# A change to a kernel

A Trainium2 kernel in raw Bass. Each change is traced through the code before it is run; then its result is given, and at the end why.

## The inputs

The reference program's inputs, by name, type and shape:

~~~text
x: float32 [16, 512, 128]
adj: float32 [512, 512]
L0_gnn_Wg0: float32 [128, 128]
L0_gnn_bg0: float32 [128]
L0_gnn_Wg1: float32 [128, 128]
L0_gnn_bg1: float32 [128]
L0_gnn_Wih: float32 [4, 512, 128]
L0_gnn_Whh: float32 [4, 512, 128]
L0_gnn_bih: float32 [4, 512]
L0_gnn_bhh: float32 [4, 512]
L1_gnn_alpha_train: float32 [512]
L1_gnn_w: float32 [128, 128]
L1_gnn_d: float32 [128]
L1_gnn_fc_in_w: float32 [128, 128]
L1_gnn_fc_in_b: float32 [128]
L2_gnn_W1: float32 [128, 128]
L2_gnn_b1: float32 [128]
L2_gnn_W2: float32 [128, 128]
L2_gnn_b2: float32 [128]
L3_gnn_W_lin: float32 [128, 128]
L3_gnn_W_val: float32 [128, 128]
L3_gnn_a: float32 [4, 32]
L3_gnn_W_out: float32 [128, 128]
L3_gnn_src: int32 [256]
L3_gnn_dst: int32 [256]
~~~

## The kernel

This version passes the check below. Parts that the changes do not touch are left out, as marked.

~~~python
from contextlib import ExitStack
from math import comb
import concourse.bass as bass
from concourse import mybir
F32 = mybir.dt.float32
I32 = mybir.dt.int32
ALU = mybir.AluOpType
ACT = mybir.ActivationFunctionType
AX = mybir.AxisListType
ds = bass.ds
P = 128
N = 512
C = N // P
B = 16
D = 128
TINY = 1e-30
HOUSE = N - 2
class Link:
    def __init__(self, eng, sem, lag=0):
        self.eng, self.sem, self.lag, self.n = eng, sem, lag, 0
    def __call__(self, ins):
        self.n += 1
        ins.then_inc(self.sem, 1)
        if self.n > self.lag:
            self.eng.wait_ge(self.sem, self.n - self.lag)
    def start(self, ins):
        self.n += 1
        ins.then_inc(self.sem, 1)
    def wait(self, back=0):
        self.eng.wait_ge(self.sem, self.n - back)
    def flush(self):
        self.eng.wait_ge(self.sem, self.n)
    def now(self, ins):
        self.n += 1
        ins.then_inc(self.sem, 1)
        self.flush()
    def restart(self):
        self.eng.sem_clear(self.sem)
        self.n = 0
def magnitude(dve, out, x):
    return dve.scalar_tensor_tensor(out=out, in0=x, scalar=-1.0, in1=x, op0=ALU.mult, op1=ALU.max)
def take(eng, sem, n=1):
    eng.wait_ge(sem, n)
    eng.sem_inc(sem, -n)
def allocators(nc, ctx):
    def sb(name, shape, dt=F32):
        return ctx.enter_context(nc.sbuf_tensor(name, shape, dt))
    def ps(name, shape, dt=F32):
        return ctx.enter_context(nc.psum_tensor(name, shape, dt))
    def sem(name):
        return ctx.enter_context(nc.semaphore(name))
    return sb, ps, sem
def laplacian(nc, k, adj, x, ins):
    with ExitStack() as ctx:
# ... lines 55 to 71 left out
        def _(sp):
# ... lines 73 to 75 left out
            def get(to, name, view):
                sp.dma_start(to, view(ins[name])).then_inc(k.weights_loaded, 16)
# ... lines 78 to 91 left out
            for i, name in enumerate(("L0_gnn_bg0", "L0_gnn_bg1", "L2_gnn_b2")):
                get(k.rows[:, i, :], name, lambda w: w.rearrange("(o r) -> o r", o=1))
            get(k.alpha[:], "L1_gnn_alpha_train", lambda w: w.rearrange("(o n) -> o n", o=1).broadcast_to([P, N]))
            for i, name in enumerate(("L3_gnn_src", "L3_gnn_dst")):
                get(k.edge_row[:, i, :], name, lambda w: w.rearrange("(o e) -> o e", o=1).broadcast_to([P, E]))
        @block.gpsimd
        def _(pool):
            link = Link(pool, pool_link)
            link(pool.memset(k.ones[:], 1.0))
            pool.affine_select(out=k.ident[:], in_=k.ones[:], compare_op=ALU.is_equal, fill=0.0, base=0,
                               pattern=[[-1, P]], channel_multiplier=1).then_inc(consts, 1)
            pool.iota(k.iota[:], pattern=[[1, N]], base=0, channel_multiplier=0,
                      allow_small_or_imprecise_dtypes=True).then_inc(consts, 1)
            pool.iota(k.node[:], pattern=[[P, C]], base=0, channel_multiplier=1,
                      allow_small_or_imprecise_dtypes=True).then_inc(consts, 1)
# ... lines 107 to 122 left out
        def _(act):
            act.wait_ge(deg_ready, 1)
            act.activation(sums[:, 5, :], sums[:, 4, :], ACT.Sqrt).then_inc(root_ready, 1)
        @block.vector
        def _(dve):
# ... lines 128 to 130 left out
            dve.wait_ge(consts, 3)
            link(dve.tensor_reduce(rows, k.adj[:], AX.X, ALU.add))
            for c in range(C):
                link(dve.tensor_tensor(dsel[:, c, :], k.adj[:, c, c * P:(c + 1) * P], k.ident[:], ALU.mult))
            link(dve.tensor_reduce(diag, dsel[:], AX.X, ALU.add))
            for c in range(C):
                dve.wait_ge(turn_ready, c + 1)
                dve.tensor_copy(k.adj_t[:, c, :], turned[:, c % 2, :]).then_inc(turn_used, 1)
            dve.wait_ge(turn_used, C)
            link(dve.tensor_reduce(cols, k.adj_t[:], AX.X, ALU.add))
            link(dve.tensor_tensor(deg, rows, cols, ALU.add))
            link(dve.tensor_tensor(deg, deg, diag, ALU.subtract))
# ... lines 143 to 146 left out
            dve.wait_ge(root_ready, 1)
            link(dve.reciprocal(inv, root))
            link(dve.tensor_tensor(inv, inv, deg, ALU.mult))
            link(dve.tensor_tensor(root, root, inv, ALU.add))
            link(dve.tensor_scalar(root, root, 0.5, None, ALU.mult))
            link(dve.reciprocal(inv, root))
            link(dve.tensor_tensor(inv, inv, good, ALU.mult))
            for c in range(C):
                dve.tensor_scalar(dsel[:, c, :], k.ident[:], inv[:, c:c + 1], None, ALU.mult).then_inc(diag_ready, 1)
            link(dve.tensor_tensor(k.neg[:], k.adj[:], k.adj_t[:], ALU.add))
            link(dve.tensor_scalar(tmp, good, -1.0, 1.0, ALU.mult, ALU.add))
            link(dve.tensor_scalar(inv, inv, 0.5, None, ALU.mult))
            dve.wait_ge(row_ready, 1)
            for c in range(C):
                link(dve.scalar_tensor_tensor(out=k.neg[:, c, :], in0=k.neg[:, c, :], scalar=inv[:, c:c + 1],
                                              in1=dinv_row[:], op0=ALU.mult, op1=ALU.mult))
            for c in range(C):
                here = k.neg[:, c, c * P:(c + 1) * P]
                link(dve.scalar_tensor_tensor(out=here, in0=k.ident[:], scalar=tmp[:, c:c + 1], in1=here,
                                              op0=ALU.mult, op1=ALU.add))
NB = 32
DELTA = 2.0 ** -50
HOSTS = range(3, 16)
WEIGHT_LOADS = 23
HALF = (slice(0, N // 2), slice(N // 2, N))
def tridiagonal(nc, k):
    with ExitStack() as ctx:
        sb, ps, sem = allocators(nc, ctx)
        BF16 = mybir.dt.bfloat16
        F16 = mybir.dt.float16
        PARTS = 3
        HALVES = 2
        A = sb("A", [P, C, N])
        parts = sb("A_parts", [P, HALVES, C, N], F16)
        row_size = sb("row_size", [P, C])
        scale = sb("scale", [P, 2], I32)
        largest = sb("largest", [P, 2])
        below = sb("below", [P, C, N])
        first = sb("first", [P, C, N])
        vwv = sb("vwv", [P, C, NB + 3, 4])
        x_parts = sb("x_parts", [P, C, PARTS], BF16)
        x_rest = sb("x_rest", [P, C])
        prod = sb("prod_x", [P, C, 2 * NB])
        xx = sb("xx", [P, 2, C])
        on_pairs = sb("x_on_pairs", [P, C, 2 * NB])
        on_pairs_sum = sb("x_on_pairs_sum", [P, 2 * NB + 4])
        ae_terms = sb("ae_terms", [P, C, 5])
        xx_sum = sb("xx_sum", [P, 2])
        prod_e = sb("prod_e", [P, C, 2 * NB + 1])
        corr_ae = sb("corr_ae", [P, 2, C])
        v_y_ae = sb("v_y_ae", [P, 2, C, PARTS + 1])
        y = sb("y", [P, C])
        vt_half = sb("vt_half", [P, C])
# ... lines 200 to 203 left out
        pp_sum = sb("pp_sum", [P, 2])
        sc = sb("sc", [P, 8])
        root = sb("root", [P, 1])
        tiny = sb("tiny", [P, 1])
# ... lines 208 to 224 left out
        graph_free = sem("graph_free")
        product = ps("product", [P, C, PARTS])
        totals = ps("totals", [P, 4])
        set_up = sem("set_up")
        dve_did = sem("tri_dve_did")
# ... lines 230 to 232 left out
        row_ready = sem("row_ready2")
        product_ready = sem("product_ready")
        dot_ready = sem("dot_ready")
        root_ready = sem("root_ready2")
        e_ready = sem("e_ready")
        column_ready = sem("column_ready")
        vt_ready = sem("vt_ready")
        half_ready = sem("half_ready")
        turned_ready = sem("turned_ready")
        sides_ready = sem("sides_ready")
        change_ready = sem("change_ready")
        cast_ready = sem("cast_ready")
        panel_kept = sem("panel_kept")
        pool_link = sem("tri_pool_link")
        scaled_ready = sem("x_scaled_ready")
        side_ready = sem("side_ready")
        x0_ready = sem("x0_ready")
        parts_ready = sem("x_parts_ready")
        newest_ready = sem("newest_ready")
        size_ready = sem("size_ready")
        largest_ready = sem("largest_ready")
        block = ctx.enter_context(nc.Block())
        q, q2, sgn, inv_nb, tau, k2, half_alpha = (sc[:, i:i + 1] for i in range(7))
        v1, v2 = totals[:, 0:1], totals[:, 1:2]
        panels = [(p, p * NB, min(NB, HOUSE - p * NB), p * NB // P) for p in range(N // NB)]
        pos = {}
        def window(c, start, steps):
            return vwv[:, c].rearrange("p j t -> p (j t)")[:, 8 + start:8 + start + 4 * steps]
        def norm_of(n):
            return totals[:, 2:4] if n >= 3 else change[:, 0, 0:2]
        @block.vector
        def _(dve):
            did = [0]
            def mark(ins, *name):
                did[0] += 1
                ins.then_inc(dve_did, 1)
                pos[name] = did[0]
            def after(*name):
                dve.wait_ge(dve_did, pos[name])
            def after_all():
                dve.wait_ge(dve_did, did[0])
            dve.wait_ge(set_up, 5)
            mark(dve.memset(vwv[:], 0.0), "clear")
            mark(dve.memset(v_y_ae[:], 0.0), "clear")
            mark(dve.tensor_reduce(row_size[:], k.neg[:], AX.X, ALU.add, apply_absolute_value=True), "row size")
            after("row size")
            dve.tensor_reduce(largest[:, 0:1], row_size[:], AX.X, ALU.max).then_inc(size_ready, 1)
            dve.wait_ge(largest_ready, 1)
            mark(dve.tensor_scalar(scale[:, 0:1], largest[:, 1:2].bitcast(I32), 0x7F800000, None, ALU.bitwise_and), "scale")
# ... lines 282 to 298 left out
            mark(dve.tensor_tensor(xx[:], vwv[:, :, 0, 1:3].rearrange("p c t -> p t c"),
                                   vwv[:, :, 0, 1].unsqueeze(1).broadcast_to([P, 2, C]), ALU.mult), "xx")
            mark(dve.tensor_tensor(x_rest[:], vwv[:, :, 0, 1], x_parts[:, :, 0], ALU.subtract), "x_rest")
            mark(dve.tensor_tensor(x_parts[:, :, 1], vwv[:, :, 0, 1], x_parts[:, :, 0], ALU.subtract), "x1")
            after("x1")
            mark(dve.tensor_tensor(x_parts[:, :, 2], x_rest[:], x_parts[:, :, 1], ALU.subtract), "x2", 0)
            mark(dve.tensor_reduce(xx_sum[:], xx[:], AX.X, ALU.add), "xx", 0)
            after_all()
            dve.sem_clear(dve_did)
            did[0] = 0
            dve.nop().then_inc(opened, 1)
            def split(p, c0):
                if c0 == C - 1:
                    return
                o = c0 * P
                n_casts = sum(C - pc0 for pp, _, _, pc0 in panels if pp < p and pc0 < C - 1)
                for i, r in enumerate(range(c0, C)):
                    dve.wait_ge(cast_ready, n_casts + i + 1)
                    mark(dve.tensor_tensor(parts[:, 1, r, o:N], A[:, r, o:N], parts[:, 0, r, o:N], ALU.subtract), "split", p)
            rows_made = [0]
            def step(j, row, c0, last):
                n = C - c0
                here, there = j % 2, 1 - j % 2
                new = min(j, 2)
                x, e = vwv[:, c0:C, here, 1], vwv[:, c0:C, here, 2]
                x_next, e_next = vwv[:, c0:C, there, 1], vwv[:, c0:C, there, 2]
                s, alpha = norm_of(n)[:, 0:1], norm_of(n)[:, 1:2]
                nb, h = off_panel[:, j:j + 1], tau_panel[:, j:j + 1]
                mask = below[:, c0:C, row + 1]
                corr, ae = corr_ae[:, 0, c0:C], corr_ae[:, 1, c0:C]
                w = vwv[:, c0:C, 2 + j, 1]
                def scaled(out, first_pair, count, by):
                    return dve.tensor_tensor(out.rearrange("p c (j t) -> p c j t", t=2),
                                             vwv[:, c0:C, 2 + first_pair:2 + first_pair + count, 0:2],
                                             by.rearrange("p (j t) -> p j t", t=2).unsqueeze(1).broadcast_to([P, n, count, 2]),
                                             ALU.mult)
                def pair_terms():
                    dve.wait_ge(coef_ready, row - row // NB)
                    mark(scaled(prod[:, c0:C, 0:2 * j], 0, j, coef[:, 0:2 * j]), "prod")
                dve.wait_ge(root_ready, row + 1)
                mark(dve.reciprocal(q, root[:]), "q")
                mark(dve.tensor_scalar(sgn, alpha, 0.0, 0.5, ALU.is_ge, ALU.subtract), "sgn")
                after("q")
                mark(dve.scalar_tensor_tensor(out=q2, in0=q, scalar=s, in1=root[:], op0=ALU.mult, op1=ALU.add), "q2")
                after("sgn")
                mark(dve.tensor_tensor(half_alpha, sgn, alpha, ALU.mult), "half_alpha")
                if j == 0:
                    dve.wait_ge(panel_kept, row // NB)
                    dve.wait_ge(column_ready, row + 1)
                    mark(dve.tensor_reduce(ae, prod_e[:, c0:C, 0:1], AX.X, ALU.add), "ae", row)
                elif n <= 2:
                    pair_terms()
                after("q2")
                mark(dve.tensor_tensor(nb, q2, sgn, ALU.mult), "nb")
                after("half_alpha")
                mark(dve.scalar_tensor_tensor(out=h, in0=q2, scalar=half_alpha, in1=s, op0=ALU.mult, op1=ALU.add), "h")
                if j and n > 2:
                    pair_terms()
                after("nb")
                mark(dve.scalar_tensor_tensor(out=v[:, c0:C], in0=e, scalar=nb, in1=x, op0=ALU.mult, op1=ALU.add), "v")
                if j:
                    mark(scaled(ae_terms[:, c0:C, 1:1 + 2 * new], j - new, new, coef[:, 2 * j:2 * j + 2 * new]), "ae_new")
                after("h")
                mark(dve.reciprocal(tau, h), "tau", row)
                dve.wait_ge(e_ready, row + 1)
                mark(dve.reciprocal(inv_nb, nb), "inv_nb", row)
                if j:
                    after("prod")
                    mark(dve.tensor_reduce(corr, prod[:, c0:C, 0:2 * j], AX.X, ALU.add), "corr")
                    after("ae_new")
                    mark(dve.tensor_reduce(ae, ae_terms[:, c0:C, 0:1 + 2 * new], AX.X, ALU.add), "ae", row)
                else:
                    mark(dve.memset(corr, 0.0), "corr")
                after("corr")
                if n > 1:
                    after("ae", row)
                    mark(dve.tensor_tensor(v_y_ae[:, :, c0:C, PARTS], corr_ae[:, :, c0:C],
                                           v[:, c0:C].unsqueeze(1).broadcast_to([P, 2, n]), ALU.mult), "v_corr_ae")
                    dve.wait_ge(product_ready, row + 1)
                    mark(dve.tensor_tensor(v_y_ae[:, 0, c0:C, 0:PARTS], product[:, c0:C, :],
                                           v[:, c0:C].unsqueeze(2).broadcast_to([P, n, PARTS]), ALU.mult), "v_y")
                    mark(dve.tensor_reduce(y[:, c0:C], product[:, c0:C, :], AX.X, ALU.add), "y_base")
                    after("v_y")
                    mark(dve.tensor_reduce(pp_sum[:], v_y_ae[:, :, c0:C, :].rearrange("p t c i -> p t (c i)"), AX.X, ALU.add),
                         "pp", row)
                else:
                    dve.wait_ge(product_ready, row + 1)
                    mark(dve.tensor_tensor(corr, product[:, c0, 0:1], corr, ALU.add), "pp", row)
                if n > 1:
                    after("y_base")
                    mark(dve.tensor_tensor(y[:, c0:C], y[:, c0:C], corr, ALU.add), "whole", row)
                    whole = y[:, c0:C]
                else:
                    whole = corr
                    pos["whole", row] = pos["pp", row]
                if not last and j >= 2:
                    rows_made[0] += 1
                    dve.wait_ge(row_ready, rows_made[0])
                    mark(scaled(prod_e[:, c0:C, 1:1 + 2 * (j - 1)], 0, j - 1, row_e[:, 0:2 * (j - 1)]), "prod_e", row + 1)
                after("whole", row)
                mark(dve.scalar_tensor_tensor(out=y_scaled[:, c0:C], in0=whole, scalar=inv_nb, in1=mask, op0=ALU.mult,
                                              op1=ALU.mult), "y_scaled")
                if not last:
                    dve.wait_ge(column_ready, row + 2)
                    if j >= 2:
                        after("prod_e", row + 1)
                    mark(dve.tensor_reduce(ae_terms[:, c0:C, 0], prod_e[:, c0:C, 0:1 + 2 * max(j - 1, 0)], AX.X, ALU.add),
                         "ae_old", row + 1)
                after("y_scaled")
# ... lines 408 to 414 left out
                dve.wait_ge(half_ready, row + 1)
                mark(dve.scalar_tensor_tensor(out=k2, in0=nb, scalar=v2, in1=v1, op0=ALU.mult, op1=ALU.add), "k2")
                if n >= 3:
                    after("x", row + 1)
                    mark(dve.tensor_tensor(xx[:, :, c0:C], vwv[:, c0:C, there, 1:3].rearrange("p c t -> p t c"),
                                           x_next.unsqueeze(1).broadcast_to([P, 2, n]), ALU.mult), "xx")
                    after("xx")
                    mark(dve.tensor_reduce(xx_sum[:], xx[:, :, c0:C], AX.X, ALU.add), "xx", row + 1)
                dve.wait_ge(side_ready, row + 1)
                after("k2")
                mark(dve.scalar_tensor_tensor(out=w, in0=vt_half[:, c0:C], scalar=k2, in1=side[:, c0:C], op0=ALU.mult,
                                              op1=ALU.subtract), "w", row)
                if not last:
                    after("w", row)
                    x_on_pairs = on_pairs[:, c0:C, 0:2 * j + 2] if n > 1 else on_pairs_sum[:, 0:2 * j + 2].unsqueeze(1)
                    mark(dve.tensor_tensor(x_on_pairs.rearrange("p c (j t) -> p c j t", t=2), vwv[:, c0:C, 2:3 + j, 1:3],
                                           x_next.unsqueeze(2).unsqueeze(3).broadcast_to([P, n, j + 1, 2]), ALU.mult),
                         "on_pairs", row + 1)
                if n > 1 and not last:
                    after("on_pairs", row + 1)
                    mark(dve.tensor_reduce(on_pairs_sum[:, 0:2 * j + 2], on_pairs[:, c0:C, 0:2 * j + 2].rearrange("p c f -> p f c"),
                                           AX.X, ALU.add), "on_pairs", row + 1)
            changed = 0
            for p, base, steps, c0 in panels:
# ... lines 439 to 474 left out
        def _(pool):
# ... lines 476 to 479 left out
            pool.affine_select(out=below[:], in_=below[:], compare_op=ALU.is_gt, fill=0.0, base=0,
                               pattern=[[P, C], [-1, N]], channel_multiplier=1).then_inc(set_up, 1)
            for t, value in ((k.refl, 0.0), (k.tau, 0.0), (k.off, 0.0), (tiny, TINY * 1e-6)):
                pool.memset(t[:], value).then_inc(set_up, 1)
            pool.wait_ge(size_ready, 1)
            pool.partition_all_reduce(largest[:, 1:2], largest[:, 0:1], P, bass.bass_isa.ReduceOp.max).then_inc(largest_ready, 1)
            for p, base, steps, c0 in panels:
# ... lines 487 to 489 left out
                for j in range(steps):
# ... lines 491 to 493 left out
                    nb, whole = off_panel[:, j:j + 1], (y[:, c0:C] if n > 1 else corr_ae[:, 0, c0:C])
                    pool.wait_ge(dve_did, pos["inv_nb", row])
                    link(pool.tensor_scalar(x_scaled[:, c0:C], x, tau, inv_nb, ALU.mult, ALU.mult))
                    pool.tensor_tensor(x_scaled[:, c0:C], x_scaled[:, c0:C], below[:, c0:C, row + 1], ALU.mult)\
                        .then_inc(scaled_ready, 1)
                    pool.wait_ge(dve_did, pos["ae", row])
                    link(pool.tensor_tensor(side[:, c0:C], corr_ae[:, 1, c0:C], nb.broadcast_to([P, n]), ALU.mult))
                    pool.wait_ge(dve_did, pos["whole", row])
# ... lines 502 to 509 left out
        def _(pe):
            def graph():
                made = [0]
                def bank():
                    if made[0]:
                        pe.wait_ge(graph_free, made[0])
                    made[0] += 1
                    return graph_ps
# ... lines 518 to 579 left out
            def norm(j, c0):
                n = C - c0
                if n >= 3:
                    pe.matmul(norm_of(n), k.ones[:], xx_sum[:], start=True, stop=True).then_inc(norm_ready, 1)
                    return
                for c in range(c0, C):
                    last = pe.matmul(norm_of(n), vwv[:, c, j % 2, 1:2].broadcast_to([P, P]), vwv[:, c, j % 2, 1:3],
                                     start=(c == c0), stop=(c == C - 1))
                last.then_inc(norm_ready, 1)
            def coefs(row, j):
                pe.wait_ge(newest_ready, row - row // NB)
                pe.wait_ge(dve_did, pos["on_pairs", row])
                used = 2 * j + 2 * min(j, 2)
                pe.matmul(coef[:, 0:used], k.ones[:], on_pairs_sum[:, 0:used], start=True, stop=True).then_inc(coef_ready, 1)
            def row_of(row, count):
                c = (row + 1) // P
                pe.matmul(row_e[:, 0:2 * count].rearrange("p (j t) -> p j t", t=2), first[:, c, row:row + 1].broadcast_to([P, P]),
                          vwv[:, c, 2:2 + count, 1:3], start=True, stop=True).then_inc(row_ready, 1)
            def products(c0, rows):
                for r in rows:
                    for c in range(c0, C):
                        for i in range(HALVES):
                            last = pe.matmul(product[:, r, 0:PARTS], parts[:, i, c, r * P:(r + 1) * P], x_parts[:, c, :],
                                             start=(c == c0 and i == 0), stop=(c == C - 1 and i == HALVES - 1))
                return last
            changed = 0
            pe.wait_ge(opened, 1)
            for p, base, steps, c0 in panels:
                n = C - c0
                for j in range(steps):
                    row = base + j
                    x_slot = j % 2
                    if row:
                        pe.wait_ge(e_ready, row)
                        pe.wait_ge(vt_ready, row)
                    if 2 <= j < steps - 1:
# ... lines 616 to 618 left out
                    if j:
                        pe.wait_ge(dve_did, pos["x" if n <= 2 else "xx", row])
                    norm(j, c0)
                    if j == 0:
                        pe.wait_ge(dve_did, pos["split", p] if n > 1 else pos["changed", p, C - 1])
                    if n > 1:
                        if row:
                            pe.wait_ge(parts_ready, row)
                        middle = c0 + (1 if n > 2 else 0)
                        if n > 2:
                            products(c0, range(c0, middle))
                        if j:
                            coefs(row, j)
                        products(c0, range(middle, C)).then_inc(product_ready, 1)
                    else:
                        if j:
                            coefs(row, j)
                        pe.matmul(product[:, c0, 0:1], A[:, c0, c0 * P:N], vwv[:, c0, x_slot, 1:2],
                                  start=True, stop=True).then_inc(product_ready, 1)
                    if p in HOSTS:
                        next(beside, None)
                    if n > 1:
                        pe.wait_ge(dve_did, pos["pp", row])
                        pe.matmul(totals[:, 0:2], k.ones[:], pp_sum[:], start=True, stop=True).then_inc(dot_ready, 1)
                    else:
                        pe.wait_ge(dve_did, pos["pp", row])
                        pe.matmul(totals[:, 0:2], v[:, c0:C].broadcast_to([P, P]), corr_ae[:, :, c0], start=True, stop=True)\
                            .then_inc(dot_ready, 1)
                o = c0 * P
                pe.wait_ge(vt_ready, base + steps)
                pe.wait_ge(dve_did, pos["w", base + steps - 1])
                for i in range(2):
                    for c in range(c0, C):
                        last = pe.transpose(change[0:4 * steps, i, c * P:(c + 1) * P], window(c, i, steps), k.ident[:])
                last.then_inc(turned_ready, 1)
                pe.wait_ge(sides_ready, 2 * (p + 1))
                for r in range(c0, C):
                    pe.matmul(change[:, r, o:N], vw_t[0:4 * steps, r * P:(r + 1) * P], wv_t[0:4 * steps, o:N],
# ... lines 657 to 665 left out
        def _(act):
            def graph():
                made = [0]
                def full():
                    made[0] += 1
                    act.wait_ge(graph_full, made[0])
                def steps(n):
                    for _ in range(n):
                        yield
                def weights():
                    turned = [to[:, 4 * i:4 * i + 4, :] for to in (wih_t, whh_t) for i in range(4)] + [k.sq_t[:]]
                    for to in turned:
                        yield from steps(2)
                        full()
                        act.copy(to, graph_ps[:].rearrange("p (g r) -> p g r", r=P)).then_inc(graph_free, 1)
                    yield from steps(1)
                    full()
                    act.copy(k.cols[:], graph_ps[:, 0:36]).then_inc(graph_free, 1)
                    yield from steps(2 * C)
                    full()
                    act.copy(rowsum[:], graph_ps[0:1, :]).then_inc(graph_free, 1)
# ... lines 687 to 703 left out
            def casts(p, c0, where):
                if c0 == C - 1:
                    return
                o = c0 * P
                for r in range(c0, C):
                    if p:
                        act.wait_ge(dve_did, pos["changed", p, r])
                    act.copy(parts[:, 0, r, o:N], A[:, r, o:N]).then_inc(cast_ready, 1)
            act.wait_ge(set_up, 5)
            act.wait_ge(opened, 1)
            for p, base, steps, c0 in panels:
                n = C - c0
                casts(p, c0, None)
                for j in range(steps):
                    row = base + j
                    if j == 0:
                        if n == 1:
                            act.wait_ge(dve_did, pos["changed", p, C - 1])
                        act.copy(prod_e[:, c0:C, 0], A[:, c0:C, row + 1]).then_inc(column_ready, 1)
                    act.wait_ge(norm_ready, row + 1)
                    act.activation(root[:], norm_of(n)[:, 0:1], ACT.Sqrt, bias=tiny[:]).then_inc(root_ready, 1)
                    act.copy(vwv[:, c0:C, 1 - j % 2, 2], first[:, c0:C, row + 1]).then_inc(e_ready, 1)
                    if p in HOSTS:
                        next(beside, None)
                    act.wait_ge(dve_did, pos["tau", row])
                    act.activation(vwv[:, c0:C, 2 + j, 0:3:2], v[:, c0:C].unsqueeze(2).broadcast_to([P, n, 2]), ACT.Copy,
                                   scale=tau).then_inc(vt_ready, 1)
                    act.wait_ge(vt_ready, row + 1)
                    act.activation(vt_half[:, c0:C], vwv[:, c0:C, 2 + j, 0], ACT.Copy, scale=0.5).then_inc(half_ready, 1)
                    if j + 1 < steps:
                        act.wait_ge(dve_did, pos["ae_old" if j else "ae", row])
                        act.copy(prod_e[:, c0:C, 0], A[:, c0:C, row + 2]).then_inc(column_ready, 1)
                    if n > 1:
                        act.wait_ge(dve_did, pos["x", row + 1])
                        act.copy(x_parts[:, c0:C, 0], vwv[:, c0:C, 1 - j % 2, 1]).then_inc(x0_ready, 1)
                    if j + 1 < steps:
                        c, new = (row + 2) // P, min(j + 1, 2)
                        act.wait_ge(dve_did, pos["w", row])
                        act.activation(on_pairs_sum[:, 2 * j + 2:2 * j + 2 + 2 * new].rearrange("p (j t) -> p j t", t=2),
                                       vwv[:, c, 3 + j - new:3 + j, 1:3], ACT.Copy, scale=first[:, c, row + 1:row + 2])\
                            .then_inc(newest_ready, 1)
                act.wait_ge(turned_ready, p + 1)
                act.copy(wv_t[0:4 * steps, c0 * P:N], change[0:4 * steps, 1, c0 * P:N]).then_inc(sides_ready, 1)
                act.activation(k.off[:, base:base + steps], off_panel[:, 0:steps], ACT.Copy, scale=-1.0)
                act.copy(k.tau[:, base:base + steps], tau_panel[:, 0:steps])
                act.copy(k.refl[:, c0:C, base:base + steps], vwv[:, c0:C, 2:2 + steps, 0])
                act.wait_ge(opened, p + 2)
# ... lines 751 to 753 left out
ROUNDS = 2
CUTS = 15
BLOCK = 8
SPLITS = (N // 32, N // 16, N // 8, N // 4, N // 2)
class Unit:
    def __init__(self, n, s, nb, nw, first, slot, t, gate0):
        self.n, self.s, self.nb, self.nw, self.first, self.slot, self.t, self.gate0 = n, s, nb, nw, first, slot, t, gate0
        self.size = nb * nw
        self.gates = [g for g in range(4) if t or g != 1]
        self.last = t == s - 1
def recurrent_units():
    units, gate = [], 0
    for s, nb in ((1, 1), (2, 2), (3, 2), (4, 4)):
        for i in range(B // nb // 2):
            for t in range(s):
                for slot in range(2):
                    u = Unit(len(units), s, nb, N // s, (2 * i + slot) * nb, slot, t, gate)
                    gate += len(u.gates)
                    units.append(u)
    return units
STEPS = 8
def eigen_and_graph(nc, k):
    L = C * CUTS
    H = N // 2
    BLOCKS = (1 + ROUNDS) * H // BLOCK
    BF16 = mybir.dt.bfloat16
    EXPONENT, TOP, ONE = 0x7F800000, 0x7F000000, 0x3F800000
    BITS = 6
    with ExitStack() as ctx:
# ... lines 783 to 823 left out
        S, S2, S3 = k.adj, k.u_t, sb("S3", [P, C, N])
# ... lines 825 to 828 left out
        M = sb("M", [P, STEPS + 1, D])
# ... lines 830 to 884 left out
        FUNCS = (ACT.Sigmoid, ACT.Sigmoid, ACT.Tanh, ACT.Sigmoid)
        COST_IH = {1: 0.65, 2: 0.85, 3: 0.85, 4: 1.05}
        shares = []
        ORDER = []
# ... lines 889 to 903 left out
        RATE = 5.0
        COST = {"power": 0.4, "term": 1.3, "back": 3.8, "turn": 1.2, "square": 4.8, "cube": 4.8, "sum": 4.8, "turn_x": 1.8,
                "once": 4.8, "twice": 4.8, "bias": 6.0}
        def cost_of(step):
            if step[0] == "gate":
                u = units[step[1]]
                return COST_IH[u.s] + (0.6 if u.t else 0.0)
            return COST[step[0]] if step[0] in COST else 3.4 if step[1] == 2 else 8.4
        by_batch = [(c, b) for b in range(B) for c in range(C)]
        def gate_bank(u, p):
            return ring[:, place["gate", u.n, p] % 4, 0:u.size]
# ... lines 915 to 929 left out
        def held(q, g, c):
            return acc[:, c, :, :] if g == 1 else k.x[:, c, q * 4:q * 4 + 4, :]
        def turned(b, j):
            return moved[:, j - 1, b % 4, :] if j else k.h[:, b, :]
        def windows(u):
            return k.h[:, u.first:u.first + u.nb, u.t:u.t + u.s * (u.nw - 1) + 1:u.s]
        def written(u):
            before = [v.n for v in units if v.s == u.s - 1 and v.last and v.first < u.first + u.nb and u.first < v.first + v.nb]
            return max(before) + 1
# ... lines 939 to 943 left out
            def gate_product(u, p):
                w, g = (u.s - 1) * 4, u.gates[p]
                here = gate_bank(u, p)
                if p == 0 and u.s > 1 and u.t == 0:
                    pe.wait_ge(state_ready, written(u))
                last = pe.matmul(here.rearrange("p (b w) -> p b w", w=u.nw), wih_t[:, w + g, :], windows(u),
                                 start=True, stop=(u.t == 0))
                if u.t:
                    if p == 0:
                        pe.wait_ge(state_ready, u.n - 1)
                    last = pe.matmul(here, whh_t[:, w + g, :], state[:, u.slot, 0:u.size], start=False, stop=True)
                return last
# ... lines 956 to 1017 left out
                        def ahead(c):
                            return pe.matmul(here, S3[:, c, nt * P:(nt + 1) * P],
                                             held(q, g + 1, c).rearrange("p b d -> p (b d)"), start=(c == 0),
                                             stop=(c == C - 1 and g == 1))
# ... lines 1022 to 1039 left out
            def rows_of(b, way, s):
                return sign[:, b, way, s:s + BLOCK, :].rearrange("p s l -> p (s l)")
# ... lines 1042 to 1082 left out
        def _(act):
            act.nop().then_inc(poly_free, 2)
            def squash(u):
                act.wait_ge(cell_ready, u.n + 1)
                act.activation(squashed[:, u.slot, 0:u.size], cell[:, u.slot, 0:u.size], ACT.Tanh).then_inc(tanh_ready, 1)
            act.activation(half, k.alpha[:], ACT.Sigmoid).then_inc(sigmoid_ready, 1)
            def graph():
                act.wait_ge(bias_added, 1)
# ... lines 1091 to 1186 left out
            def state_of(u):
                pool.wait_ge(tanh_ready, u.n + 1)
                og, th = gate[:, u.slot, 3, 0:u.size], squashed[:, u.slot, 0:u.size]
                if u.last:
                    pool.tensor_tensor(windows(u), og.rearrange("p (b w) -> p b w", w=u.nw),
                                       th.rearrange("p (b w) -> p b w", w=u.nw), ALU.mult).then_inc(state_ready, 1)
                else:
                    pool.tensor_tensor(state[:, u.slot, 0:u.size], og, th, ALU.mult).then_inc(state_ready, 1)
# ... lines 1195 to 1219 left out
        def _(dve):
# ... lines 1221 to 1250 left out
            def beside():
                j = blocks[0]
                blocks[0] += 1
                if j == at["moments"]:
                    norm.dve_moments(dve)
                if j == at["scale"]:
                    norm.dve_shift(dve)
# ... lines 1258 to 1325 left out
            def refine(first, pieces):
                link(dve.tensor_scalar(width[:], width[:], 1.0 / pieces, None, ALU.mult))
                link(dve.tensor_scalar(steps[:], k.iota[:, first:first + CUTS], width[:], None, ALU.mult))
                link(dve.tensor_tensor(cut, steps[:].unsqueeze(1).broadcast_to([P, C, CUTS]),
                                       k.lam[:].unsqueeze(2).broadcast_to([P, C, CUTS]), ALU.add))
                link.restart()
                sweep(scaled=(first == 0))
                link(dve.tensor_tensor(fewer, count[:].rearrange("p (g j) -> p g j", g=C),
                                       need[:].unsqueeze(2).broadcast_to([P, C, CUTS]), ALU.is_ge))
                link(dve.tensor_reduce(above[:], fewer, AX.X, ALU.add))
# ... lines 1336 to 1425 left out
            link(dve.tensor_tensor(gam[:], k.vec[:], k.vec[:], ALU.mult))
            dve.tensor_reduce(length[:], gam[:], AX.X, ALU.add).then_inc(length_ready, 1)
            dve.tensor_copy(tops[:, 0:1], k.lam[:, C - 1:C]).then_inc(top_ready, 1)
            dve.wait_ge(root_ready, 1)
# ... lines 1430 to 1434 left out
            def join(m, c):
                link(dve.tensor_scalar(se, k.off[:, m - 1:m], 0.0, 2.0, ALU.is_ge, ALU.mult))
                link(dve.tensor_scalar(se, se, -1.0, None, ALU.add))
                link(dve.tensor_tensor(ae, se, k.off[:, m - 1:m], ALU.mult))
                link(dve.tensor_tensor(a, k.vec[:, :, m - 1], length[:], ALU.mult))
                link(dve.tensor_tensor(b, k.vec[:, :, m], length[:], ALU.mult))
                link(dve.tensor_scalar(b, b, se, None, ALU.mult))
                link(dve.tensor_tensor(c, a, b, ALU.add))
                link(dve.tensor_tensor(d, a, b, ALU.subtract))
            def signs(out, x, factor=1.0):
                link(dve.tensor_scalar(out, x, 0.0, 2.0 * factor, ALU.is_ge, ALU.mult))
                link(dve.tensor_scalar(out, out, -factor, None, ALU.add))
# ... lines 1447 to 1480 left out
def back_transform(nc, k):
    LEVELS = 7
    with ExitStack() as ctx:
# ... lines 1484 to 1499 left out
        ALL = [(c, b) for c in range(C) for b in range(B)]
        @block.scalar
        def _(act):
            for first in range(0, C * B, 4):
                norm.sums(act, ALL[first:first + 4])
            norm.act_root(act)
            norm.act_tiles(act, ALL)
        @block.gpsimd
        def _(pool):
            pool.affine_select(out=upper[:], in_=k.ones[:], compare_op=ALU.is_gt, fill=0.0, base=0,
                               pattern=[[1, P]], channel_multiplier=-1).then_inc(consts, 1)
# ... lines 1511 to 1513 left out
            def mine(last):
                turn[0] += 1
                last.then_inc(pe_done, 1)
                pe.wait_ge(dve_done, turn[0])
# ... lines 1518 to 1558 left out
            def theirs():
                turn[0] += 1
                dve.wait_ge(pe_done, turn[0])
            def done():
                dve.drain().then_inc(dve_done, 1)
# ... lines 1564 to 1608 left out
class Moments:
# ... lines 1610 to 1639 left out
    def act_root(self, act):
        act.wait_ge(self.var_ready, 1)
        act.activation(self.root, self.squares, ACT.Sqrt).then_inc(self.root_ready, 1)
    def dve_scale(self, dve):
        self.dve_moments(dve)
        self.dve_shift(dve)
    def dve_moments(self, dve):
        dve.wait_ge(self.squared, C * B)
        dve.tensor_scalar(self.squares, self.squares, 1.0 / D, 1e-5, ALU.mult, ALU.add).then_inc(self.var_ready, 1)
    def dve_shift(self, dve):
        dve.wait_ge(self.root_ready, 1)
        dve.reciprocal(self.root, self.root).then_inc(self.link, 1)
        dve.wait_ge(self.link, 1)
        dve.tensor_tensor(self.shift, self.neg_mean, self.root, ALU.mult).then_inc(self.scale_ready, 1)
    def act_tiles(self, act, tiles):
        act.wait_ge(self.scale_ready, 1)
        for c, b in tiles:
            i = c * B + b
            to = self.k.x[:, c, b, :]
            act.activation(to, to, ACT.Identity, bias=self.shift[:, i:i + 1], scale=self.root[:, i:i + 1])\
                .then_inc(self.act_done, 1)
    def dve_tiles(self, dve, tiles):
        for c, b in tiles:
            i = c * B + b
            to = self.k.x[:, c, b, :]
            dve.tensor_scalar(to, to, self.neg_mean[:, i:i + 1], self.root[:, i:i + 1], ALU.add, ALU.mult)\
                .then_inc(self.dve_done, 1)
DVE_TILES = [(c, b) for c in range(C) for b in range(10)]
ACT_TILES = [(c, b) for c in range(C) for b in range(10, B)]
E = 256
HEADS = 4
EC = E // P
DH = D // HEADS
def spectral(nc, k):
    with ExitStack() as ctx:
# ... lines 1675 to 1742 left out
        def _(pool):
            pool.memset(a_cols[:], 0.0).then_inc(pool_done, 1)
        @block.vector
        def _(dve):
# ... lines 1747 to 1750 left out
            for i in range(B + 2):
# ... lines 1752 to 1757 left out
                if 0 <= b:
                    dve.wait_ge(ready[2], b + 1)
                    dve.tensor_tensor(res[:, :, b, :], bank[2][:, b % 2, :].rearrange("p (c d) -> p c d", d=D),
                                      bias[:].unsqueeze(1).broadcast_to([P, C, D]), ALU.add).then_inc(done[2], 1)
            for j in range(16):
                g, nt = j // C, j % C
# ... lines 1764 to 1845 left out
        def _(sp):
            for c in range(C):
                sp.wait_ge(norm.dve_done, (c + 1) * len(DVE_TILES) // C)
                sp.wait_ge(norm.act_done, (c + 1) * len(ACT_TILES) // C)
                sp.dma_start(out[:, c * P:(c + 1) * P, :].rearrange("b p d -> p b d"), k.x[:, c]).then_inc(stored, 16)
            sp.wait_ge(stored, 16 * C)
# ... lines 1852 to 1854 left out
            def theirs():
                turn[0] += 1
                pe.wait_ge(dve_done, turn[0])
            def mine(last):
                last.then_inc(pe_done, 1)
# ... lines 1860 to 1931 left out
        def _(act):
            act.wait_ge(to_act, 1)
            act.activation(log_row[:], tmp[:, 0, :], ACT.Ln).then_inc(act_done, 1)
            act.wait_ge(to_act, 2)
            act.activation(score[:], top[:], ACT.Exp).then_inc(act_done, 1)
            for b in range(B):
                act.wait_ge(added, b + 1)
                norm.sums(act, [(c, b) for c in range(C)])
            norm.act_root(act)
            norm.act_tiles(act, ACT_TILES)
# ... lines 1942 to 1945 left out
            def theirs():
                turn[0] += 1
                dve.wait_ge(pe_done, turn[0])
            def mine():
                dve.drain().then_inc(dve_done, 1)
# ... lines 1951 to 2038 left out
        k.alpha = sb("alpha", [P, N])
# ... lines 2040 to 2048 left out
            k.tau = sb("tau", [P, N])
# ... lines 2050 to 2068 left out
def kernel(**inputs):
# ... lines 2070 to 2075 left out
    for name in inputs:
        a = _np.ascontiguousarray(inputs[name])
        arrays[name + "_dram"] = a
        ins[name] = nc.dram_tensor(name + "_dram", a.shape, _mybir.dt.from_np(a.dtype), kind="ExternalInput").ap()
    out = nc.dram_tensor("out_dram", (16, 512, 128), _mybir.dt.float32, kind="ExternalOutput").ap()
# ... lines 2081 to 2084 left out
~~~

## The check

Each version is built for the chip and then run in the instruction-level simulator with its race detector on. The run must end, and the outputs must be finite and agree with the reference within bounds. A version can fail by a data race, a semaphore race, a deadlock, NaN or inf, wrong values, a read of memory that it has not written, or a refusal by the build. The simulator fills memory that was never written with NaN and refuses most reads of bytes that still belong to an earlier tile.

## Change 1, to the kernel above

~~~diff
--- before.py
+++ after.py
@@ -166,7 +166,7 @@
                                               op0=ALU.mult, op1=ALU.add))
 NB = 32
 DELTA = 2.0 ** -50
-HOSTS = range(3, 16)
+HOSTS_FROM, HOST_STEP = 1, 8
 WEIGHT_LOADS = 23
 HALF = (slice(0, N // 2), slice(N // 2, N))
 def tridiagonal(nc, k):
@@ -252,12 +252,14 @@
         size_ready = sem("size_ready")
         largest_ready = sem("largest_ready")
         block = ctx.enter_context(nc.Block())
-        q, q2, sgn, inv_nb, tau, k2, half_alpha = (sc[:, i:i + 1] for i in range(7))
+        q, q2, sgn, inv_nb, tau, k2 = (sc[:, i:i + 1] for i in range(6))
         v1, v2 = totals[:, 0:1], totals[:, 1:2]
         panels = [(p, p * NB, min(NB, HOUSE - p * NB), p * NB // P) for p in range(N // NB)]
         pos = {}
         def window(c, start, steps):
             return vwv[:, c].rearrange("p j t -> p (j t)")[:, 8 + start:8 + start + 4 * steps]
+        def hosts(p, j, n):
+            return p >= HOSTS_FROM and (n < C or j >= HOST_STEP)
         def norm_of(n):
             return totals[:, 2:4] if n >= 3 else change[:, 0, 0:2]
         @block.vector
@@ -340,8 +342,6 @@
                 mark(dve.tensor_scalar(sgn, alpha, 0.0, 0.5, ALU.is_ge, ALU.subtract), "sgn")
                 after("q")
                 mark(dve.scalar_tensor_tensor(out=q2, in0=q, scalar=s, in1=root[:], op0=ALU.mult, op1=ALU.add), "q2")
-                after("sgn")
-                mark(dve.tensor_tensor(half_alpha, sgn, alpha, ALU.mult), "half_alpha")
                 if j == 0:
                     dve.wait_ge(panel_kept, row // NB)
                     dve.wait_ge(column_ready, row + 1)
@@ -350,40 +350,40 @@
                     pair_terms()
                 after("q2")
                 mark(dve.tensor_tensor(nb, q2, sgn, ALU.mult), "nb")
-                after("half_alpha")
-                mark(dve.scalar_tensor_tensor(out=h, in0=q2, scalar=half_alpha, in1=s, op0=ALU.mult, op1=ALU.add), "h")
                 if j and n > 2:
                     pair_terms()
                 after("nb")
                 mark(dve.scalar_tensor_tensor(out=v[:, c0:C], in0=e, scalar=nb, in1=x, op0=ALU.mult, op1=ALU.add), "v")
                 if j:
                     mark(scaled(ae_terms[:, c0:C, 1:1 + 2 * new], j - new, new, coef[:, 2 * j:2 * j + 2 * new]), "ae_new")
+                mark(dve.scalar_tensor_tensor(out=h, in0=nb, scalar=alpha, in1=s, op0=ALU.mult, op1=ALU.add), "h")
+                if j:
+                    after("ae_new")
+                    mark(dve.tensor_reduce(ae, ae_terms[:, c0:C, 0:1 + 2 * new], AX.X, ALU.add), "ae", row)
+                    after("prod")
+                    mark(dve.tensor_reduce(corr, prod[:, c0:C, 0:2 * j], AX.X, ALU.add), "corr")
+                else:
+                    mark(dve.memset(corr, 0.0), "corr")
                 after("h")
                 mark(dve.reciprocal(tau, h), "tau", row)
-                dve.wait_ge(e_ready, row + 1)
-                mark(dve.reciprocal(inv_nb, nb), "inv_nb", row)
-                if j:
-                    after("prod")
-                    mark(dve.tensor_reduce(corr, prod[:, c0:C, 0:2 * j], AX.X, ALU.add), "corr")
-                    after("ae_new")
-                    mark(dve.tensor_reduce(ae, ae_terms[:, c0:C, 0:1 + 2 * new], AX.X, ALU.add), "ae", row)
-                else:
-                    mark(dve.memset(corr, 0.0), "corr")
-                after("corr")
+                dve.wait_ge(product_ready, row + 1)
                 if n > 1:
-                    after("ae", row)
+                    mark(dve.tensor_tensor(v_y_ae[:, 0, c0:C, 0:PARTS], product[:, c0:C, :],
+                                           v[:, c0:C].unsqueeze(2).broadcast_to([P, n, PARTS]), ALU.mult), "v_y")
+                    after("corr")
                     mark(dve.tensor_tensor(v_y_ae[:, :, c0:C, PARTS], corr_ae[:, :, c0:C],
                                            v[:, c0:C].unsqueeze(1).broadcast_to([P, 2, n]), ALU.mult), "v_corr_ae")
-                    dve.wait_ge(product_ready, row + 1)
-                    mark(dve.tensor_tensor(v_y_ae[:, 0, c0:C, 0:PARTS], product[:, c0:C, :],
-                                           v[:, c0:C].unsqueeze(2).broadcast_to([P, n, PARTS]), ALU.mult), "v_y")
+                    dve.wait_ge(e_ready, row + 1)
+                    mark(dve.reciprocal(inv_nb, nb), "inv_nb", row)
                     mark(dve.tensor_reduce(y[:, c0:C], product[:, c0:C, :], AX.X, ALU.add), "y_base")
-                    after("v_y")
+                    after("v_corr_ae")
                     mark(dve.tensor_reduce(pp_sum[:], v_y_ae[:, :, c0:C, :].rearrange("p t c i -> p t (c i)"), AX.X, ALU.add),
                          "pp", row)
                 else:
-                    dve.wait_ge(product_ready, row + 1)
+                    after("corr")
                     mark(dve.tensor_tensor(corr, product[:, c0, 0:1], corr, ALU.add), "pp", row)
+                    dve.wait_ge(e_ready, row + 1)
+                    mark(dve.reciprocal(inv_nb, nb), "inv_nb", row)
                 if n > 1:
                     after("y_base")
                     mark(dve.tensor_tensor(y[:, c0:C], y[:, c0:C], corr, ALU.add), "whole", row)
@@ -635,7 +635,7 @@
                             coefs(row, j)
                         pe.matmul(product[:, c0, 0:1], A[:, c0, c0 * P:N], vwv[:, c0, x_slot, 1:2],
                                   start=True, stop=True).then_inc(product_ready, 1)
-                    if p in HOSTS:
+                    if hosts(p, j, n):
                         next(beside, None)
                     if n > 1:
                         pe.wait_ge(dve_did, pos["pp", row])
@@ -723,7 +723,7 @@
                     act.wait_ge(norm_ready, row + 1)
                     act.activation(root[:], norm_of(n)[:, 0:1], ACT.Sqrt, bias=tiny[:]).then_inc(root_ready, 1)
                     act.copy(vwv[:, c0:C, 1 - j % 2, 2], first[:, c0:C, row + 1]).then_inc(e_ready, 1)
-                    if p in HOSTS:
+                    if hosts(p, j, n):
                         next(beside, None)
                     act.wait_ge(dve_did, pos["tau", row])
                     act.activation(vwv[:, c0:C, 2 + j, 0:3:2], v[:, c0:C].unsqueeze(2).broadcast_to([P, n, 2]), ACT.Copy,
~~~

### Trace

1. The diff, in order.
   - `HOSTS` is replaced by `HOSTS_FROM, HOST_STEP = 1, 8`.
   - `half_alpha` is dropped; `sc[:, 6:7]` becomes unused. `sc` is [P, 8].
   - `hosts(p, j, n)` is new.
   - `step`: the `half_alpha` multiply and its `after("sgn")` go.
   - `step`: `h` moves behind `v` and `ae_new`, and becomes `nb * alpha + s`. It touches `totals[:, 2:4]` or `change[:, 0, 0:2]` in PSUM.
   - `step`: `ae` and `corr` move before `tau`.
   - `step`: the `product_ready` wait moves up, and `v_y` now precedes `v_corr_ae`.
   - `step`: the `e_ready` wait and `inv_nb` move down. For n > 1 they sit between `v_corr_ae` and `y_base`; for n == 1 they sit after `pp`.
   - PE and ACT loops: `p in HOSTS` becomes `hosts(p, j, n)`, which steers `next(beside, None)`.

2. Host counts. Before: panels 3 to 15 at every row, 12 * 32 + 30 = 414 calls. After: panels 1 to 3 at j = 8..31 give 72, and panels 4 to 15 (n < 4) give 11 * 32 + 30 = 382, so 454. Both engines evaluate the same function with the same `p, j, n`, so they make equal numbers of calls, and `next(beside, None)` tolerates exhaustion. Most of the generator bodies and any other use of `HOSTS` are left out, so nothing is claimed about those lines.

3. Can the earlier hosting make PE and ACT wait on each other? At one row, ACT issues `root_ready` and `e_ready` before its `next(beside, None)`, and `vt_ready` after it. PE reaches its call after the product. That product needs `e_ready` and `vt_ready` at `row`, which earlier rows supply, plus `parts_ready` and, through `coefs`, `newest_ready`. None of these comes from ACT's later work in the same row. A `graph_full` wait in ACT's call t is met by PE's calls up to t if the two generators pair as the printed `weights` suggests. The printed lines show no cycle here.

4. Arithmetic of `h`. Old: `q2 * (sgn * alpha) + s`. New: `nb = q2 * sgn`, then `nb * alpha + s`. The value is the same apart from rounding. Does the instruction now break the PSUM input rule? `in0=nb` is in SBUF, `in1=s` is in PSUM, and `scalar=alpha` is a PSUM pointer scalar. The Trainium skill's PSUM page allows a VectorE instruction one tensor input from PSUM and says that pointer scalars do not count. The operands are legal.

5. Ordering of `h`. `after("nb")` stands before `v`, hence before `h`. `dve_did` rises by 1 per marked instruction, and a wait for position k with only k such increments issued up to there needs them all. `nb` itself reads `sgn` behind `after("q2")`; `sgn` is marked before `q2`, so the removed `after("sgn")` is not missed there.

6. PSUM bank of `totals`. PE's dot matmul writes `totals[:, 0:2]` while `h` reads `totals[:, 2:4]`, the same bank for n >= 3. PE waits for `pos["pp", row]`, whose count includes `h`. The next norm matmul comes later still. No overlap arises.

7. `ae` and `corr` earlier. Could they overwrite `corr_ae` while GpSimd still reads the previous row's values? Within a panel, DVE waits for `side_ready` of the previous row before `w`, and GpSimd's `side` work reads `corr_ae` before producing that side. The lines that raise `side_ready` are left out. The current row's `ae` has `after("ae_new")`, and `corr` has `after("prod")`. For j = 0, `ae` is made earlier from `prod_e` behind `column_ready`, and `corr` is a memset. These inputs are ordered.

8. n > 1, first trip (row 0, j = 0), positions relative to the row's start: q 1, sgn 2, q2 3, ae 4, nb 5, v 6, h 7, corr 8, tau 9, v_y 10, v_corr_ae 11, inv_nb 12, y_base 13, pp 14, whole 15. `v_y` reads `v` behind `after("h")`, which covers 6. `v_corr_ae` follows `after("corr")`, covering `ae` at 4 as well. `pp` waits for 11 and so also has `v_y` at 10. The sum `whole` waits for 13. `y_scaled` then waits for `after("whole", row)`, 15, which includes `inv_nb` at 12. The n > 1 path holds.

9. n == 1: panels 12 to 15, from row 384. The new order is:
   `mark(dve.tensor_tensor(corr, product[:, c0, 0:1], corr, ALU.add), "pp", row)`
   `dve.wait_ge(e_ready, row + 1)`
   `mark(dve.reciprocal(inv_nb, nb), "inv_nb", row)`
   and then `whole = corr`, with `pos["whole", row] = pos["pp", row]`.
   At row 384, j = 0: q 1, sgn 2, q2 3, ae 4, nb 5, v 6, h 7, corr 8, tau 9, pp 10, inv_nb 11, y_scaled 12. `after("whole", row)` therefore asks only for 10.

10. Does anything else order `y_scaled` after the reciprocal? `y_scaled` takes `scalar=inv_nb`, which position 11 writes. At j = 0 the `prod_e` branch is not entered, so the wait for 10 is all that stands between the two DVE instructions. Ten increments can all come from instructions up to `pp`, so the wait may pass while `reciprocal` is unfinished. The `e_ready` wait precedes the reciprocal and says nothing of its completion. GpSimd does wait for `pos["inv_nb", row]`, but DVE awaits `side_ready` only later, before `w`.

11. Is issue order on DVE enough? The Trainium skill's VectorE page says that the DRAIN between two Vector instructions does not make a same-engine read-after-write safe. Its measured example is close to this case: a [P,1] statistic used as the next instruction's per-partition scalar was read stale without a semaphore. The read of `inv_nb` is unordered.

12. A middle trip, row 389, j = 5: q 1, sgn 2, q2 3, prod 4, nb 5, v 6, ae_new 7, h 8, ae 9, corr 10, tau 11, pp 12, inv_nb 13, prod_e 14, y_scaled 15. `after("whole", row)` waits for 12. `prod_e` and a `row_ready` wait stand between, but `row_ready` comes from PE's `row_of`, whose operands are `first` and `vwv`, and shows nothing about 13. On the last row, 509, `last` drops `prod_e` and the wait again names `pp`. In the old code at j = 0 the order was tau 9, inv_nb 10, corr 11, pp 12, so waiting for `pp` covered `inv_nb`. The move loses that cover on every n == 1 row.

13. Remaining consumers. GpSimd reads `tau` and `inv_nb` behind `pos["inv_nb", row]`, later than `tau`. PE's n == 1 dot matmul reads `v` and `corr_ae` behind `pos["pp", row]`, which covers them. Neither needs the moved reciprocal through another name.

14. Weighing. The fault met first is at row 384: a DVE write of `sc[:, 3:4]` and the following DVE read of it with no wait covering the write. A race detector should report this whatever values the run happens to produce; a stale finite `inv_nb` would only be a later symptom. Hosting depends partly on unseen lines and gives no concrete fault. The forecast is a data race on `inv_nb` between `reciprocal` and `y_scaled` in the n == 1 panels.

Verdict before the run: it fails with a data race (chance of passing: 5 in 100).

### Result

The version failed with a data race.

~~~text
RaceCondition: Single-core race (core 0)
READ(sc) without proper synchronization with prior op WRITE(sc) which is DVE instruction #10551, but this READ is only synchronized with DVE instructions through #10550.
Prior Instruction I-21271 : DVE Reciprocal wait:S[e_ready]>=385 out=[dt.float32@sc_set+3:[[8, 128], [1, 1]]] in=[dt.float32@off_panel_set:[[32, 128], [1, 1]]]  update:S[tri_dve_did]++1
Current Instruction I-21273 : DVE TensorScalarPtr wait:S[tri_dve_did]>=12 out=[dt.float32@y_scaled_set+3:[[4, 128], [1, 1]]] in=[dt.float32@corr_ae_set+3:[[8, 128], [1, 1]], dt.float32@sc_set+3:[[8, 128], [1, 1]], dt.float32@below_set+1921:[[2048, 128], [512, 1]]] op0=AluOpType.mult reverse0=False op1=AluOpType.mult reverse1=False apply_transpose=False is_tensor_scalar_addr=False is_scalar_tensor_tensor=True is_tensor_tensor_scan=False negate_second_output=False  update:S[tri_dve_did]++1
~~~

## Trying a fix

Step 10 found this fault: #10551 is the `inv_nb` reciprocal of row 384 (`e_ready` 385), and the `y_scaled` wait for 12 stops at `pp`, #10550. That 12 is step 9's relative 10, likely plus two left-out marks. The wait must reach `inv_nb`.

~~~diff
--- before.py
+++ after.py
@@ -391,5 +391,5 @@
                 else:
                     whole = corr
-                    pos["whole", row] = pos["pp", row]
+                    pos["whole", row] = pos["inv_nb", row]
                 if not last and j >= 2:
                     rows_made[0] += 1
~~~

For n == 1, `after("whole", row)` now counts the reciprocal, and with it `pp`, on all 126 such rows. GpSimd already awaits `inv_nb` before `whole`, so its wait grows no stricter. The reciprocal needs only `e_ready`, which ACT raises without awaiting `whole`, so no cycle appears. PE keeps its wait on `pp`. The remaining risk is a later fault, likely in left-out hosting lines, hidden behind row 384. Chance of passing: 90 in 100.

The patched version passed the check.

The pass confirms that `y_scaled` is ordered after the reciprocal at n == 1 and that the check finds no second fault behind it; the patched version was not run on a chip. The patch cures the fault and gives up no part of the change, since the reciprocal stays behind `pp`. "needs only `e_ready`" is too narrow: `product_ready` and `after("corr")` stand before it too. The two extra marks remain a guess at left-out lines.

## Why change 1 failed

The deciding rule is from the Trainium skill's VectorE page: the DRAIN does not make a same-engine read-after-write safe. Before the change, `inv_nb` was marked ahead of `corr` and `pp`, so the `whole` alias to `pp` counted it. The page reports stale per-partition scalars on trn2, removed by one intervening DVE op. A chip would be at risk where nothing intervenes, as at row 384 (not run).

The trace in hindsight. The forecast was right. Steps 9 and 10 decided it, and they hold: the gap of one instruction that they count is the gap in the message. The recounts hold as well: 414 and 454 host calls, 12 and 13 at row 389, and the old order `inv_nb` 10, `corr` 11, `pp` 12. Steps 2, 3 and 7 rest partly on left-out lines, namely the generator bodies and the code raising `side_ready`; step 12 rests on lines 616 to 618, which likely hold the call of `row_of`. The patched version keeps the hosting and the moved `h`, `ae` and `corr`, and passed, which settles those doubts for the simulator only. The trace named no second fault, and the run showed none.

To carry over. When a producer is moved past the instruction whose position a later wait names, recompute in each branch whether that wait still counts the producer; here the alias of `whole` to `pp` at n == 1 lost it, and Vector issue order did not replace it.
